# A change to a kernel

A Trainium2 kernel in Tile for eight cores. Each change is traced through the code before it is run; then its result is given, and at the end why.

## The reference

~~~python
import numpy as np
import jax
import jax.numpy as jnp
def _softmax(x, axis=-1):
    return jax.nn.softmax(x, axis=axis)
def _gelu(x):
    return jax.nn.gelu(x, approximate=True)
def _silu(x):
    return jax.nn.silu(x)
def _sigmoid(x):
    return jax.nn.sigmoid(x)
def _layernorm(x, axis=-1, eps=1e-05):
    m = jnp.mean(x, axis=axis, keepdims=True)
    v = jnp.var(x, axis=axis, keepdims=True)
    return (x - m) / jnp.sqrt(v + eps)
def _scatter_add(tgt, idx, src, axis=0):
    return tgt.at[idx].add(src)
def _segment_sum(src, seg, n):
    return jax.ops.segment_sum(src, seg, n)
kernel_name = 'mk_xattn_ffn_d1_seqx_r4_86066b'
def setup_float32(seed: int=0):
    np.random.seed(seed)
    _w = jnp.asarray
    def _rec_inputs():
        import jax
        import jax.numpy as jnp
        _rk = jax.random.key(0)
        x = 7.22e-05 + 1 * jax.random.normal(jax.random.fold_in(_rk, 1), (4, 512, 512), jnp.float32)
        _lenS = 512 - jax.random.randint(jax.random.fold_in(_rk, 7), (4,), 0, max(1, 512 // 4) + 1, jnp.int32)
        _lenS2 = 512 - jax.random.randint(jax.random.fold_in(_rk, 8), (4,), 0, max(1, 512 // 4) + 1, jnp.int32)
        _ctx_1024P = jax.random.normal(jax.random.fold_in(_rk, 11), (4, 16, 256), jnp.float32)
        _ctx_1024c = jax.random.dirichlet(jax.random.fold_in(_rk, 511), 0.3 * jnp.ones((16,), jnp.float32), (4, 512))
        _ctx_1024t = jnp.einsum('bsk,bkd->bsd', _ctx_1024c, _ctx_1024P)
        _ctx_1024t = _ctx_1024t * jax.lax.rsqrt(jnp.mean(jnp.square(_ctx_1024t)) + 1e-12) * 0.953939
        ctx_1024 = 2.81802e-05 + 1.00001 * (_ctx_1024t + 0.3 * jax.random.normal(jax.random.fold_in(_rk, 611), (4, 512, 256), jnp.float32))
        return (x, ctx_1024)
    x, ctx_1024 = _rec_inputs()
    def _L0_xattn_setup():
        import jax, jax.numpy as jnp
        import numpy as np
        key = jax.random.key(0)
        ks = jax.random.split(key, 6)
        B, L, N, C, D = (8, 128, 512, 256, 128)
        return {'teacher_logits': jax.random.normal(ks[0], (B, L, N), dtype=jnp.float32), 'teacher_features': jax.random.normal(ks[1], (B, N, C), dtype=jnp.float32), 'Wq': jax.random.normal(ks[2], (D, C), dtype=jnp.float32) * (1.0 / np.sqrt(C)), 'bq': jnp.zeros((D,), dtype=jnp.float32), 'Wk': jax.random.normal(ks[3], (D, C), dtype=jnp.float32) * (1.0 / np.sqrt(C)), 'bk': jnp.zeros((D,), dtype=jnp.float32)}
    _L0_xattn_all = _L0_xattn_setup()
    _L0_xattn_in = {k: v for k, v in _L0_xattn_all.items() if k in ('Wq', 'bq', 'Wk', 'bk')}
    del _L0_xattn_all
    def _L0_ffn_setup():
        import jax, jax.numpy as jnp
        import numpy as np
        EPS = 1e-08
        def _bit_quant(w):
            scale = jnp.maximum(jnp.mean(jnp.abs(w)), EPS)
            w_ternary = jnp.clip(jnp.round(w / scale), -1.0, 1.0)
            return w + jax.lax.stop_gradient(w_ternary - w)
        key = jax.random.key(0)
        k = jax.random.split(key, 5)
        emb, dff = (512, 2048)
        B, S = (4, 512)
        x = jax.random.normal(k[0], (B, S, emb), dtype=jnp.float32)
        w1 = jax.random.normal(k[1], (dff, emb), dtype=jnp.float32) * 0.02
        b1 = jax.random.normal(k[2], (dff,), dtype=jnp.float32) * 0.02
        w2 = jax.random.normal(k[3], (emb, dff), dtype=jnp.float32) * 0.02
        b2 = jax.random.normal(k[4], (emb,), dtype=jnp.float32) * 0.02
        return {'x': x, 'w1': w1, 'b1': b1, 'w2': w2, 'b2': b2}
    _L0_ffn_all = _L0_ffn_setup()
    _L0_ffn_in = {k: v for k, v in _L0_ffn_all.items() if k in ('w1', 'b1', 'w2', 'b2')}
    del _L0_ffn_all
    return {'x': x, 'ctx_1024': ctx_1024, 'L0_xattn_Wq': _L0_xattn_in['Wq'], 'L0_xattn_bq': _L0_xattn_in['bq'], 'L0_xattn_Wk': _L0_xattn_in['Wk'], 'L0_xattn_bk': _L0_xattn_in['bk'], 'L0_ffn_w1': _L0_ffn_in['w1'], 'L0_ffn_b1': _L0_ffn_in['b1'], 'L0_ffn_w2': _L0_ffn_in['w2'], 'L0_ffn_b2': _L0_ffn_in['b2']}
def reference_float32(x, ctx_1024, L0_xattn_Wq, L0_xattn_bq, L0_xattn_Wk, L0_xattn_bk, L0_ffn_w1, L0_ffn_b1, L0_ffn_w2, L0_ffn_b2):
    import jax
    import jax.numpy as jnp
    def _L0_xattn_ref(teacher_logits, teacher_features, Wq, bq, Wk, bk):
        import jax, jax.numpy as jnp
        import numpy as np
        query = jnp.einsum('bnc,dc->bnd', teacher_features, Wq) + bq
        key = jnp.einsum('bnc,dc->bnd', teacher_features, Wk) + bk
        energy = jnp.einsum('bnd,bmd->bnm', query, key)
        attention = jax.nn.softmax(energy, axis=-1)
        x_m = jnp.einsum('bln,bmn->blm', teacher_logits, attention)
        return x_m
    def _L0_ffn_ref(x, w1, b1, w2, b2):
        import jax, jax.numpy as jnp
        import numpy as np
        EPS = 1e-08
        def _bit_quant(w):
            scale = jnp.maximum(jnp.mean(jnp.abs(w)), EPS)
            w_ternary = jnp.clip(jnp.round(w / scale), -1.0, 1.0)
            return w + jax.lax.stop_gradient(w_ternary - w)
        w1q = _bit_quant(w1)
        w2q = _bit_quant(w2)
        h = jnp.einsum('bsd,fd->bsf', x, w1q) + b1
        h = jax.nn.gelu(h, approximate=False)
        return jnp.einsum('bsf,df->bsd', h, w2q) + b2
    x = x + _L0_xattn_ref(_layernorm(x, axis=-1), ctx_1024, L0_xattn_Wq, L0_xattn_bq, L0_xattn_Wk, L0_xattn_bk)
    x = x + _L0_ffn_ref(_layernorm(x, axis=-1), L0_ffn_w1, L0_ffn_b1, L0_ffn_w2, L0_ffn_b2)
    return x
_drawn_inputs = setup_float32
def setup_float32(seed=0):
    import zlib
    import numpy as np
    out = dict(_drawn_inputs(seed))
    spreads = {'L0_xattn_bq': (0.0, 0.1), 'L0_xattn_bk': (0.0, 2.0)}
    factors = {'L0_ffn_b1': 57.884, 'L0_ffn_b2': 64.0}
    for name, (base, spread) in spreads.items():
        noise = np.random.default_rng([zlib.crc32(name.encode()), seed]).standard_normal(out[name].shape)
        drawn = base * np.exp(spread * noise) if base else spread * noise
        out[name] = jnp.asarray(drawn.astype(out[name].dtype))
    for name, factor in factors.items():
        out[name] = (out[name] * factor).astype(out[name].dtype)
    return out
def setup_inputs():
    return {k: jnp.asarray(v).astype(jnp.bfloat16) for k, v in setup_float32(0).items()}
def reference(**inputs):
    out = reference_float32(**{k: v.astype(jnp.float32) for k, v in inputs.items()})
    return jax.tree.map(lambda v: v.astype(jnp.bfloat16), out)
~~~

## The kernel

This version passes the check below.

~~~python
from concourse import bass, mybir
from concourse.libnrt import PhysicalAddress, get_dma_mask_from_physical, logical_to_physical_core_id
from concourse.masks import make_identity
ALL = ("core_a", "core_b", "hbm")
BF = mybir.dt.bfloat16
F32 = mybir.dt.float32
ALU = mybir.AluOpType
ACTF = mybir.ActivationFunctionType
AX = mybir.AxisListType
ENG = mybir.EngineType
EPS = 1e-5
def input_shard_spec():
    return {
        "x": (("core_a", "core_b"), "hbm", None),
        "ctx_1024": (("core_a", "core_b"), None, None),
        "L0_ffn_w1": (ALL, None),
        "L0_ffn_w2": (None, ALL),
    }
def peer_phys(arm, rank):
    return logical_to_physical_core_id(arm.logical - arm.logical % 8 + rank, arm.node_id_4, trn_type="TRN2")
def route(arm, rank):
    phys = peer_phys(arm, rank)
    pa = PhysicalAddress.from_phys(phys, node_id=arm.node_id_4)
    return dict(pid=pa.pnc, routing_id=pa.rid, dma_engine_mask=get_dma_mask_from_physical(int(arm) % 128, phys))
def kernel(tc, ins, outs):
    nc = tc.nc
    G = [list(range(8))]
    x, ctx = ins["x"], ins["ctx_1024"]
    wq, wk = ins["L0_xattn_Wq"], ins["L0_xattn_Wk"]
    bq = ins["L0_xattn_bq"]
    w1, w2, b1, b2 = ins["L0_ffn_w1"], ins["L0_ffn_w2"], ins["L0_ffn_b1"], ins["L0_ffn_b2"]
    out = outs[0].rearrange("b s d -> (b s) d").rearrange("(r t p) d -> t p r d", t=2, p=128)
    V, A, P, T = nc.vector, nc.scalar, nc.gpsimd, nc.tensor
    CH = [(0, 0, 256), (0, 256, 512), (1, 0, 256), (1, 256, 512)]
    with tc.sbuf_pool(name="sb", bufs=1) as sb, tc.psum_pool(name="psw", bufs=1) as psw, tc.psum_pool(
        name="psz", bufs=2
    ) as psz, tc.psum_pool(name="ps", bufs=4) as psp, tc.manual_schedule():
        def bank(dt=F32):
            return psp.tile([128, 512 if dt == F32 else 1024], dt, name="bank", tag="bank")
        def zbank():
            return psz.tile([128, 512], F32, name="zbank", tag="zbank")
        def S(shape, dt, name):
            return sb.tile(shape, dt, name=name)
        c_sb, wqk = S([128, 4, 256], BF, "c_sb"), S([128, 2, 256], BF, "wqk")
        w1_sb, w2_sb, x_sb = S([128, 2, 512], BF, "w1_sb"), S([128, 4, 256], BF, "w2_sb"), S([128, 2, 512], BF, "x_sb")
        brow, bqs, b2_sb = S([16, 128], BF, "brow"), S([128, 1], BF, "bqs"), S([128, 512], BF, "b2_sb")
        zw = S([128, 128], BF, "zw")
        ident, nident = S([128, 128], BF, "ident"), S([128, 128], BF, "nident")
        scl = S([128, 128], F32, "scl")
        half = S([128, 2], F32, "half")
        tiny = S([128, 2], F32, "tiny")
        asum = [S([128, 1], F32, f"asum{w}") for w in range(2)]
        asall = [S([128, 8, 1], F32, f"asall{w}") for w in range(2)]
        W1 = [S([128, 8, 512], BF, f"W1_{j}") for j in range(2)]
        W2 = [S([128, 8, 512], BF, f"W2_{j}") for j in range(2)]
        aT = [S([128, 2, 4, 128], BF, f"aT{m}") for m in range(2)]
        ys = [S([128, 8, b - a], BF, f"ys{i}") for i, (t, a, b) in enumerate(CH)]
        A.dma_start(out=wqk[:, 0, :], in_=wq[:, :])
        A.dma_start(out=wqk[:, 1, :], in_=wk[:, :])
        cv = ctx[0].rearrange("(t p) c -> p t c", p=128)
        nc.sync.dma_start(out=c_sb[:, 0:2, :], in_=cv[:, 0:2, :])
        nc.sync.dma_start(out=c_sb[:, 2:4, :], in_=cv[:, 2:4, :])
        nc.sync.dma_start(out=x_sb[:], in_=x[0].rearrange("(t p) d -> p t d", p=128))
        nc.sync.dma_start(out=w1_sb[:], in_=w1.rearrange("(j p) d -> p j d", p=128))
        nc.sync.dma_start(out=w2_sb[:], in_=w2.rearrange("(o p) f -> p o f", p=128))
        nc.sync.dma_start(out=brow[:], in_=b1.rearrange("(t p) -> t p", p=128))
        nc.sync.dma_start(out=b2_sb[:], in_=b2.rearrange("(o p) -> o p", o=1).broadcast_to([128, 512]))
        V.memset(zw[:], 0.0)
        V.memset(tiny[:], 0.0)
        make_identity(nc, ident[:])
        P.dma_start(out=bqs[:], in_=bq.rearrange("(p o) -> p o", o=1))
        nel = 2048 * 512
        V.memset(scl[:], 0.5 / nel)
        V.memset(half[:], -0.5)
        V.tensor_scalar(out=nident[:], in0=ident[:], scalar1=-1.0, scalar2=None, op0=ALU.mult)
        A.activation(out=tiny[:, 1:2], in_=tiny[:, 0:1], func=ACTF.Exp)
        misc = psw.tile([128, 512], F32, name="misc")
        warm = psw.tile([128, 512], F32, name="warm")[:, 0:128]
        wkp, b1p = misc[:, 128:130], misc[:, 144:160]
        thp = [misc[:, 160:168], misc[:, 168:176]]
        def heat(n):
            for _ in range(n):
                T.matmul(warm, lhsT=zw[:], rhs=zw[:], start=True, stop=True)
        def tr(dst, src):
            T.transpose(out=dst, in_=src, identity=ident[:])
        with tc.collective(
            replica_groups=G,
            shared_outs=[t[:] for t in (*asall, *W1, *W2, *aT, *ys)],
            sems=9 + len(CH),
        ) as cc:
            s = cc.sems
            pat = "R p f -> S p R f"
            heat(19)
            ct = S([128, 2, 512], BF, "ct")
            ctp = bank(BF)
            ctv = ctp[:].rearrange("p (c n) -> p c n", c=2)
            def ctrans(h):
                for c in range(2):
                    for t in (2 * h, 2 * h + 1):
                        tr(ctv[:, c, t * 128 : (t + 1) * 128], c_sb[:, t, c * 128 : (c + 1) * 128])
                V.tensor_copy(out=ct[:, :, h * 256 : h * 256 + 256], in_=ctv[:, :, h * 256 : h * 256 + 256])
            ctrans(0)
            heat(1)
            mp, up = bank(), bank()
            msb = S([128, 2, 256], BF, "msb")
            for c in range(2):
                T.matmul(
                    mp[:, c * 256 : c * 256 + 256], lhsT=wqk[:, 0, c * 128 : (c + 1) * 128], rhs=wqk[:, 1, :],
                    start=True, stop=True,
                )
            A.copy(out=msb[:].rearrange("p c e -> p (c e)"), in_=mp[:])
            ctrans(1)
            heat(1)
            for c in range(2):
                T.matmul(
                    wkp[:, c : c + 1], lhsT=wqk[:, 1, c * 128 : (c + 1) * 128], rhs=bqs[:], start=True, stop=True
                )
            wkb = S([128, 2], F32, "wkb")
            V.tensor_copy(out=wkb[:], in_=wkp)
            heat(5)
            st = S([128, 2, 2, 6], F32, "st")
            mvx = S([128, 2, 2], F32, "mvx")
            V.bn_stats(out=st[:, 0, 0, :], in_=x_sb[:, 0, 0:256])
            V.bn_stats(out=st[:, 0, 1, :], in_=x_sb[:, 0, 256:512])
            for arm in tc.SwitchCoreId([ENG.PE]):
                h = arm.logical % 2
                for e_ in range(2):
                    for c in range(2):
                        T.matmul(
                            up[:, e_ * 256 : e_ * 256 + 256], lhsT=msb[:, c, e_ * 128 : (e_ + 1) * 128],
                            rhs=ct[:, c, h * 256 : h * 256 + 256], start=(c == 0), stop=(c == 1),
                        )
            junk = S([128, 1024], BF, "junk")
            def abs_sum(w, src):
                A.activation(out=junk[:], in_=src, func=ACTF.Abs, accum_out=asum[w][:])
            def exchange_sums(w):
                cc.remote_dma_broadcast_einops(asall[w][:], asum[w][:], remote_sem=s[w], repeat=pat)
                cc.wait_inc(s[w], 16, acquire=[asall[w][:]])
            uT = S([128, 2, 2, 128], BF, "uT")
            upv = up[:].rearrange("p (e m q) -> p m e q", e=2, m=2)
            V.bn_stats(out=st[:, 1, 0, :], in_=x_sb[:, 1, 0:256])
            for m in range(2):
                V.tensor_tensor(
                    out=uT[:, m], in0=upv[:, m],
                    in1=wkb[:].rearrange("p (e o) -> p e o", o=1).broadcast_to([128, 2, 128]), op=ALU.add,
                )
            V.bn_stats(out=st[:, 1, 1, :], in_=x_sb[:, 1, 256:512])
            abs_sum(0, w1_sb[:].rearrange("p j d -> p (j d)"))
            exchange_sums(0)
            xtp = bank(BF)
            xT = S([128, 4, 256], BF, "xT")
            for n in range(4):
                for t in range(2):
                    tr(xtp[:, n * 256 + t * 128 : n * 256 + (t + 1) * 128], x_sb[:, t, n * 128 : (n + 1) * 128])
            A.copy(out=xT[:].rearrange("p n l -> p (n l)"), in_=xtp[:])
            e = [zbank(), zbank()]
            for m in range(2):
                for c in range(2):
                    T.matmul(e[m][:], lhsT=uT[:, m, c, :], rhs=ct[:, c, :], start=(c == 0), stop=(c == 1))
            nmax, ssum, rsum = S([128, 2], F32, "nmax"), S([128, 2], F32, "ssum"), S([128, 2], F32, "rsum")
            pe_ = [S([128, 512], BF, f"pe{m}") for m in range(2)]
            pn = [S([128, 512], BF, f"pn{m}") for m in range(2)]
            pT = [S([128, 4, 128], BF, f"pT{m}") for m in range(2)]
            for m in range(2):
                V.tensor_reduce(out=nmax[:, m : m + 1], in_=e[m][:], axis=AX.X, op=ALU.max, negate=True)
                A.activation(
                    out=pe_[m][:], in_=e[m][:], func=ACTF.Exp, bias=nmax[:, m : m + 1], scale=1.0,
                    accum_out=ssum[:, m : m + 1],
                )
            abs_sum(1, w2_sb[:].rearrange("p o f -> p (o f)"))
            T.matmul(b1p, lhsT=brow[:], rhs=ident[0:16, 0:16], start=True, stop=True)
            b1T = S([128, 16], F32, "b1T")
            for t in range(2):
                V.bn_aggr(out=mvx[:, t, :], in_=st[:, t])
            vx, rx, sx = S([128, 2], F32, "vx"), S([128, 2], F32, "rx"), S([128, 2], F32, "sx")
            ex, nb = S([128, 2], F32, "ex"), S([128, 2], F32, "nb")
            V.tensor_scalar(out=vx[:], in0=mvx[:, :, 1], scalar1=EPS, scalar2=None, op0=ALU.add)
            P.tensor_tensor(out=rx[:], in0=vx[:], in1=half[:], op=ALU.pow)
            heat(14)
            th = [S([128, 1], F32, f"th{w}") for w in range(2)]
            def thresholds(w):
                T.matmul(thp[w], lhsT=scl[:], rhs=asall[w][:].rearrange("p r c -> p (r c)"), start=True, stop=True)
                tr_ = S([128, 1], F32, f"tr{w}")
                V.tensor_reduce(out=tr_[:], in_=thp[w], axis=AX.X, op=ALU.add)
                V.tensor_scalar(out=th[w][:], in0=tr_[:], scalar1=0.5e-8, scalar2=None, op0=ALU.max)
            def norm(m):
                V.reciprocal(out=rsum[:, m : m + 1], in_=ssum[:, m : m + 1])
                V.tensor_scalar(out=pn[m][:], in0=pe_[m][:], scalar1=rsum[:, m : m + 1], scalar2=None, op0=ALU.mult)
            ptp = bank(BF)
            def ptrans(m):
                for n in range(4):
                    tr(ptp[:, (m * 4 + n) * 128 : (m * 4 + n + 1) * 128], pn[m][:, n * 128 : (n + 1) * 128])
                V.tensor_copy(
                    out=pT[m][:].rearrange("p n m -> p (n m)"), in_=ptp[:, m * 512 : m * 512 + 512]
                )
            gl = [[S([128, 1024], BF, f"gl{w}{i}") for i in range(2)] for w in range(2)]
            q = [[S([128, 512], BF, f"q{w}_{j}") for j in range(2)] for w in range(2)]
            raw = [w1_sb[:].rearrange("p j d -> p (j d)"), w2_sb[:].rearrange("p o f -> p (o f)")]
            def qgt(w):
                V.tensor_scalar(out=gl[w][0][:], in0=raw[w], scalar1=th[w][:], scalar2=None, op0=ALU.is_gt)
            def qlt(w):
                V.tensor_scalar(
                    out=gl[w][1][:], in0=raw[w], scalar1=-1.0, scalar2=th[w][:], op0=ALU.mult, op1=ALU.is_gt
                )
            def qtrans(w, j):
                qp = bank()
                for k in range(4):
                    c0 = (j * 4 + k) * 128 if w == 0 else (k * 2 + j) * 128
                    for i, idn in enumerate((ident, nident)):
                        T.matmul(
                            qp[:, k * 128 : (k + 1) * 128], lhsT=gl[w][i][:, c0 : c0 + 128], rhs=idn[:],
                            start=(i == 0), stop=(i == 1),
                        )
                return qp
            def wsend(dst, src, sem):
                cc.remote_dma_broadcast_einops(dst[:], src[:], remote_sem=sem, repeat=pat)
                cc.wait_inc(sem, 16, acquire=[dst[:]])
            norm(0)
            thresholds(0)
            norm(1)
            ptrans(0)
            heat(4)
            ptrans(1)
            V.tensor_tensor(out=sx[:], in0=vx[:], in1=rx[:], op=ALU.mult)
            xs = [S([128, 512], BF, f"xs{t}") for t in range(2)]
            A.mul(out=xs[0][:], in_=x_sb[:, 0, :], mul=sx[:, 0:1])
            V.tensor_scalar(out=xs[1][:], in0=x_sb[:, 1, :], scalar1=sx[:, 1:2], scalar2=None, op0=ALU.mult)
            for arm in tc.SwitchCoreId([ENG.Pool]):
                me = arm.logical % 8
                for m in range(2):
                    dst = aT[m][:, me % 2]
                    cc.remote_dma(dst, pT[m][:], remote_sem=s[6 + m], local_sem=s[8], **route(arm, me ^ 1))
                    cc.remote_dma(dst, pT[m][:], remote_sem=s[6 + m], local_sem=s[8], **route(arm, me))
            for m in range(2):
                cc.wait_inc(s[6 + m], 32, acquire=[aT[m][:]])
            exchange_sums(1)
            qgt(0)
            qlt(0)
            heat(12)
            for j in range(2):
                qp = qtrans(0, j)
                A.copy(out=q[0][j][:], in_=qp[:])
                wsend(W1[j], q[0][j], s[2 + j])
            A.activation(out=tiny[:, 1:2], in_=tiny[:, 0:1], func=ACTF.Gelu)
            V.tensor_scalar(out=ex[:], in0=vx[:], scalar1=EPS, scalar2=None, op0=ALU.mult)
            V.tensor_tensor(out=nb[:], in0=mvx[:, :, 0], in1=rx[:], op=ALU.mult)
            V.tensor_copy(out=b1T[:], in_=b1p)
            heat(4)
            z = [zbank(), zbank()]
            stz = S([128, 2, 2, 6], F32, "stz")
            mvz, rz, nmz = S([128, 2, 2], F32, "mvz"), S([128, 2], F32, "rz"), S([128, 2], F32, "nmz")
            zc = [S([128, 512], BF, f"zc{t}") for t in range(2)]
            dz = [S([128, 128], BF, f"dz{t}") for t in range(2)]
            xnT = [S([128, 4, 128], BF, f"xnT{t}") for t in range(2)]
            def zview(t, m):
                return z[t][:].rearrange("p (h g c) -> p h g c", h=2, g=2)[:, :, m, :]
            def zmm(t, m):
                for n in range(4):
                    T.matmul(
                        zview(t, m), lhsT=xT[:, n, t * 128 : (t + 1) * 128], rhs=aT[m][:, :, n, :],
                        start=False, stop=(n == 3 and m == 1), skip_group_check=True,
                    )
            for t in range(2):
                T.matmul(z[t][:], lhsT=ident[:], rhs=xs[t][:], start=True, stop=False, skip_group_check=True)
            for t in range(2):
                zmm(t, 0)
            heat(3)
            for t in range(2):
                zmm(t, 1)
            def ln_head(t):
                if t == 0:
                    V.bn_stats(out=stz[:, t, 0, :], in_=z[t][:])
                V.bn_aggr(out=mvz[:, t, :], in_=stz[:, t, 0, :])
                V.tensor_tensor(out=rz[:, t : t + 1], in0=mvz[:, t, 1:2], in1=ex[:, t : t + 1], op=ALU.add)
                P.tensor_tensor(out=rz[:, t : t + 1], in0=rz[:, t : t + 1], in1=half[:, 0:1], op=ALU.pow)
                V.tensor_scalar(out=nmz[:, t : t + 1], in0=mvz[:, t, 0:1], scalar1=-1.0, scalar2=None, op0=ALU.mult)
                A.activation(out=zc[t][:], in_=z[t][:], func=ACTF.Identity, bias=nmz[:, t : t + 1], scale=1.0)
            def ln_tail(t):
                V.tensor_scalar(out=dz[t][:], in0=ident[:], scalar1=rz[:, t : t + 1], scalar2=None, op0=ALU.mult)
                heat(24 if t == 0 else 0)
                tp = bank()
                for k in range(4):
                    T.matmul(
                        tp[:, k * 128 : (k + 1) * 128], lhsT=zc[t][:, k * 128 : (k + 1) * 128], rhs=dz[t][:],
                        start=True, stop=True,
                    )
                o = xnT[t][:].rearrange("p k l -> p (k l)")
                if t == 0:
                    V.tensor_copy(out=o[:, 0:256], in_=tp[:, 0:256])
                    A.copy(out=o[:, 256:512], in_=tp[:, 256:512])
                else:
                    V.tensor_copy(out=o, in_=tp[:])
            ln_head(0)
            V.bn_stats(out=stz[:, 1, 0, :], in_=z[1][:])
            ln_tail(0)
            ln_head(1)
            thresholds(1)
            qgt(1)
            hT = S([128, 2, 16, 128], BF, "hT")
            def mm1(t, j, halves=(0, 1)):
                for g in halves:
                    hp = bank()
                    for i in range(4):
                        r = g * 4 + i
                        for k in range(4):
                            T.matmul(
                                hp[:, i * 128 : (i + 1) * 128], lhsT=W1[j][:, r, k * 128 : (k + 1) * 128],
                                rhs=xnT[t][:, k, :], start=(k == 0), stop=(k == 3),
                            )
                    for i in range(4):
                        r = g * 4 + i
                        A.activation(
                            out=hT[:, t, j * 8 + r, :], in_=hp[:, i * 128 : (i + 1) * 128], func=ACTF.Gelu,
                            bias=b1T[:, r * 2 + j : r * 2 + j + 1], scale=1.0,
                        )
            def mm2(c, j):
                t, a, b = CH[c]
                for r in range(8):
                    T.matmul(
                        y[c][:, 0 : b - a], lhsT=hT[:, t, j * 8 + r, :], rhs=W2[j][:, r, a:b],
                        start=(j == 0 and r == 0), stop=(j == 1 and r == 7),
                    )
            def addy(c):
                t, a, b = CH[c]
                V.tensor_add(out=ys[c][:, 0], in0=y[c][:, 0 : b - a], in1=x1b[:, t, a:b])
            def emit(cs):
                for arm in tc.SwitchCoreId([ENG.Pool, ENG.SP]):
                    me = arm.logical % 8
                    for c in cs:
                        t, a, b = CH[c]
                        if me:
                            cc.remote_dma(ys[c][:, me], ys[c][:, 0], remote_sem=s[9 + c], **route(arm, 0))
                        else:
                            n = sum(
                                get_dma_mask_from_physical(peer_phys(arm, r), int(arm) % 128).bit_count()
                                for r in range(1, 8)
                            )
                            cc.wait_inc(s[9 + c], n, acquire=[ys[c][:, 1:8]])
                            nc.sync.dma_start(out=out[t][:, :, a:b], in_=ys[c][:])
            def qsend(j):
                qp = qtrans(1, j)
                V.tensor_copy(out=q[1][j][:], in_=qp[:])
                wsend(W2[j], q[1][j], s[4 + j])
            mm1(0, 0, (0,))
            ln_tail(1)
            qlt(1)
            mm1(0, 0, (1,))
            qsend(0)
            mm1(1, 0, (0,))
            qsend(1)
            cc.wait_inc(s[8], 64, acquire_for_writing=[pT[0][:], pT[1][:]], block_collective=True)
            x1b = S([128, 2, 512], F32, "x1b")
            b2m = S([128, 2, 512], F32, "b2m")
            for t in range(2):
                V.tensor_scalar(
                    out=b2m[:, t, :], in0=b2_sb[:], scalar1=nb[:, t : t + 1], scalar2=None, op0=ALU.subtract
                )
                V.scalar_tensor_tensor(
                    out=x1b[:, t, :], in0=z[t][:], scalar=rx[:, t : t + 1], in1=b2m[:, t, :], op0=ALU.mult, op1=ALU.add
                )
            mm1(1, 0, (1,))
            mm1(0, 1)
            y = [zbank(), zbank()]
            mm2(0, 0)
            mm2(1, 0)
            mm1(1, 1, (0,))
            mm2(0, 1)
            addy(0)
            mm1(1, 1, (1,))
            mm2(1, 1)
            addy(1)
            emit((0, 1))
            y += [bank(), bank()]
            mm2(2, 0)
            mm2(2, 1)
            addy(2)
            mm2(3, 0)
            mm2(3, 1)
            addy(3)
            emit((2, 3))
~~~

## The check

Each version is built for the chip and then run in the instruction-level simulator with its race detector on. The run must end, and the outputs must be finite and agree with the reference within bounds. A version can fail by a data race, a semaphore race, a deadlock, NaN or inf, wrong values, a read of memory that it has not written, or a refusal by the build. The simulator fills memory that was never written with NaN and refuses most reads of bytes that still belong to an earlier tile. Tile gives a tile its slot at its first write; tiles of one tag take their slots in the order in which the code first writes them, while other ready work may be reordered; a deadlock over slots is found when the kernel is built.

## Change 1, to the kernel above

~~~diff
--- before.py
+++ after.py
@@ -32,13 +32,9 @@
     out = outs[0].rearrange("b s d -> (b s) d").rearrange("(r t p) d -> t p r d", t=2, p=128)
     V, A, P, T = nc.vector, nc.scalar, nc.gpsimd, nc.tensor
     CH = [(0, 0, 256), (0, 256, 512), (1, 0, 256), (1, 256, 512)]
-    with tc.sbuf_pool(name="sb", bufs=1) as sb, tc.psum_pool(name="psw", bufs=1) as psw, tc.psum_pool(
-        name="psz", bufs=2
-    ) as psz, tc.psum_pool(name="ps", bufs=4) as psp, tc.manual_schedule():
-        def bank(dt=F32):
-            return psp.tile([128, 512 if dt == F32 else 1024], dt, name="bank", tag="bank")
-        def zbank():
-            return psz.tile([128, 512], F32, name="zbank", tag="zbank")
+    with tc.sbuf_pool(name="sb", bufs=1) as sb, tc.psum_pool(name="ps", bufs=1) as psp, tc.manual_schedule():
+        def bank(i, dt=F32):
+            return psp.tile([128, 512 if dt == F32 else 1024], dt, name=f"bank{i}", tag=f"bank{i}")
         def S(shape, dt, name):
             return sb.tile(shape, dt, name=name)
         c_sb, wqk = S([128, 4, 256], BF, "c_sb"), S([128, 2, 256], BF, "wqk")
@@ -51,7 +47,8 @@
         tiny = S([128, 2], F32, "tiny")
         asum = [S([128, 1], F32, f"asum{w}") for w in range(2)]
         asall = [S([128, 8, 1], F32, f"asall{w}") for w in range(2)]
-        W1 = [S([128, 8, 512], BF, f"W1_{j}") for j in range(2)]
+        W1h = [S([128, 8, 256], BF, f"W1h_{i}") for i in range(2)]
+        W1 = [None, S([128, 8, 512], BF, "W1_1")]
         W2 = [S([128, 8, 512], BF, f"W2_{j}") for j in range(2)]
         aT = [S([128, 2, 4, 128], BF, f"aT{m}") for m in range(2)]
         ys = [S([128, 8, b - a], BF, f"ys{i}") for i, (t, a, b) in enumerate(CH)]
@@ -74,8 +71,8 @@
         V.memset(half[:], -0.5)
         V.tensor_scalar(out=nident[:], in0=ident[:], scalar1=-1.0, scalar2=None, op0=ALU.mult)
         A.activation(out=tiny[:, 1:2], in_=tiny[:, 0:1], func=ACTF.Exp)
-        misc = psw.tile([128, 512], F32, name="misc")
-        warm = psw.tile([128, 512], F32, name="warm")[:, 0:128]
+        misc = bank(7)
+        warm = bank(6)[:, 0:128]
         wkp, b1p = misc[:, 128:130], misc[:, 144:160]
         thp = [misc[:, 160:168], misc[:, 168:176]]
         def heat(n):
@@ -85,14 +82,14 @@
             T.transpose(out=dst, in_=src, identity=ident[:])
         with tc.collective(
             replica_groups=G,
-            shared_outs=[t[:] for t in (*asall, *W1, *W2, *aT, *ys)],
-            sems=9 + len(CH),
+            shared_outs=[t[:] for t in (*asall, *W1h, W1[1], *W2, *aT, *ys)],
+            sems=11 + len(CH),
         ) as cc:
             s = cc.sems
             pat = "R p f -> S p R f"
             heat(19)
             ct = S([128, 2, 512], BF, "ct")
-            ctp = bank(BF)
+            ctp = bank(0, BF)
             ctv = ctp[:].rearrange("p (c n) -> p c n", c=2)
             def ctrans(h):
                 for c in range(2):
@@ -100,24 +97,22 @@
                         tr(ctv[:, c, t * 128 : (t + 1) * 128], c_sb[:, t, c * 128 : (c + 1) * 128])
                 V.tensor_copy(out=ct[:, :, h * 256 : h * 256 + 256], in_=ctv[:, :, h * 256 : h * 256 + 256])
             ctrans(0)
-            heat(1)
-            mp, up = bank(), bank()
-            msb = S([128, 2, 256], BF, "msb")
+            heat(2)
+            ctrans(1)
+            mp, up = [bank(1), bank(2)], bank(3)
+            msb = [S([128, 256], BF, f"msb{c}") for c in range(2)]
             for c in range(2):
                 T.matmul(
-                    mp[:, c * 256 : c * 256 + 256], lhsT=wqk[:, 0, c * 128 : (c + 1) * 128], rhs=wqk[:, 1, :],
-                    start=True, stop=True,
-                )
-            A.copy(out=msb[:].rearrange("p c e -> p (c e)"), in_=mp[:])
-            ctrans(1)
-            heat(1)
+                    mp[c][:, 0:256], lhsT=wqk[:, 0, c * 128 : (c + 1) * 128], rhs=wqk[:, 1, :], start=True, stop=True
+                )
+                (A.copy, V.tensor_copy)[c](out=msb[c][:], in_=mp[c][:, 0:256])
             for c in range(2):
                 T.matmul(
                     wkp[:, c : c + 1], lhsT=wqk[:, 1, c * 128 : (c + 1) * 128], rhs=bqs[:], start=True, stop=True
                 )
             wkb = S([128, 2], F32, "wkb")
             V.tensor_copy(out=wkb[:], in_=wkp)
-            heat(5)
+            heat(4)
             st = S([128, 2, 2, 6], F32, "st")
             mvx = S([128, 2, 2], F32, "mvx")
             V.bn_stats(out=st[:, 0, 0, :], in_=x_sb[:, 0, 0:256])
@@ -127,7 +122,7 @@
                 for e_ in range(2):
                     for c in range(2):
                         T.matmul(
-                            up[:, e_ * 256 : e_ * 256 + 256], lhsT=msb[:, c, e_ * 128 : (e_ + 1) * 128],
+                            up[:, e_ * 256 : e_ * 256 + 256], lhsT=msb[c][:, e_ * 128 : (e_ + 1) * 128],
                             rhs=ct[:, c, h * 256 : h * 256 + 256], start=(c == 0), stop=(c == 1),
                         )
             junk = S([128, 1024], BF, "junk")
@@ -138,22 +133,21 @@
                 cc.wait_inc(s[w], 16, acquire=[asall[w][:]])
             uT = S([128, 2, 2, 128], BF, "uT")
             upv = up[:].rearrange("p (e m q) -> p m e q", e=2, m=2)
-            V.bn_stats(out=st[:, 1, 0, :], in_=x_sb[:, 1, 0:256])
             for m in range(2):
                 V.tensor_tensor(
                     out=uT[:, m], in0=upv[:, m],
                     in1=wkb[:].rearrange("p (e o) -> p e o", o=1).broadcast_to([128, 2, 128]), op=ALU.add,
                 )
-            V.bn_stats(out=st[:, 1, 1, :], in_=x_sb[:, 1, 256:512])
+            V.bn_stats(out=st[:, 1, 0, :], in_=x_sb[:, 1, 0:256])
             abs_sum(0, w1_sb[:].rearrange("p j d -> p (j d)"))
             exchange_sums(0)
-            xtp = bank(BF)
+            xtp = bank(4, BF)
             xT = S([128, 4, 256], BF, "xT")
             for n in range(4):
                 for t in range(2):
                     tr(xtp[:, n * 256 + t * 128 : n * 256 + (t + 1) * 128], x_sb[:, t, n * 128 : (n + 1) * 128])
             A.copy(out=xT[:].rearrange("p n l -> p (n l)"), in_=xtp[:])
-            e = [zbank(), zbank()]
+            e = [bank(0), bank(1)]
             for m in range(2):
                 for c in range(2):
                     T.matmul(e[m][:], lhsT=uT[:, m, c, :], rhs=ct[:, c, :], start=(c == 0), stop=(c == 1))
@@ -167,15 +161,9 @@
                     out=pe_[m][:], in_=e[m][:], func=ACTF.Exp, bias=nmax[:, m : m + 1], scale=1.0,
                     accum_out=ssum[:, m : m + 1],
                 )
-            abs_sum(1, w2_sb[:].rearrange("p o f -> p (o f)"))
+            V.bn_stats(out=st[:, 1, 1, :], in_=x_sb[:, 1, 256:512])
             T.matmul(b1p, lhsT=brow[:], rhs=ident[0:16, 0:16], start=True, stop=True)
             b1T = S([128, 16], F32, "b1T")
-            for t in range(2):
-                V.bn_aggr(out=mvx[:, t, :], in_=st[:, t])
-            vx, rx, sx = S([128, 2], F32, "vx"), S([128, 2], F32, "rx"), S([128, 2], F32, "sx")
-            ex, nb = S([128, 2], F32, "ex"), S([128, 2], F32, "nb")
-            V.tensor_scalar(out=vx[:], in0=mvx[:, :, 1], scalar1=EPS, scalar2=None, op0=ALU.add)
-            P.tensor_tensor(out=rx[:], in0=vx[:], in1=half[:], op=ALU.pow)
             heat(14)
             th = [S([128, 1], F32, f"th{w}") for w in range(2)]
             def thresholds(w):
@@ -186,13 +174,11 @@
             def norm(m):
                 V.reciprocal(out=rsum[:, m : m + 1], in_=ssum[:, m : m + 1])
                 V.tensor_scalar(out=pn[m][:], in0=pe_[m][:], scalar1=rsum[:, m : m + 1], scalar2=None, op0=ALU.mult)
-            ptp = bank(BF)
             def ptrans(m):
+                ptp = bank(2 + m, BF)
                 for n in range(4):
-                    tr(ptp[:, (m * 4 + n) * 128 : (m * 4 + n + 1) * 128], pn[m][:, n * 128 : (n + 1) * 128])
-                V.tensor_copy(
-                    out=pT[m][:].rearrange("p n m -> p (n m)"), in_=ptp[:, m * 512 : m * 512 + 512]
-                )
+                    tr(ptp[:, n * 128 : (n + 1) * 128], pn[m][:, n * 128 : (n + 1) * 128])
+                (V.tensor_copy, A.copy)[m](out=pT[m][:].rearrange("p n m -> p (n m)"), in_=ptp[:, 0:512])
             gl = [[S([128, 1024], BF, f"gl{w}{i}") for i in range(2)] for w in range(2)]
             q = [[S([128, 512], BF, f"q{w}_{j}") for j in range(2)] for w in range(2)]
             raw = [w1_sb[:].rearrange("p j d -> p (j d)"), w2_sb[:].rearrange("p o f -> p (o f)")]
@@ -202,8 +188,8 @@
                 V.tensor_scalar(
                     out=gl[w][1][:], in0=raw[w], scalar1=-1.0, scalar2=th[w][:], op0=ALU.mult, op1=ALU.is_gt
                 )
-            def qtrans(w, j):
-                qp = bank()
+            def qtrans(w, j, b):
+                qp = bank(b)
                 for k in range(4):
                     c0 = (j * 4 + k) * 128 if w == 0 else (k * 2 + j) * 128
                     for i, idn in enumerate((ident, nident)):
@@ -216,15 +202,16 @@
                 cc.remote_dma_broadcast_einops(dst[:], src[:], remote_sem=sem, repeat=pat)
                 cc.wait_inc(sem, 16, acquire=[dst[:]])
             norm(0)
-            thresholds(0)
             norm(1)
             ptrans(0)
-            heat(4)
+            for t in range(2):
+                V.bn_aggr(out=mvx[:, t, :], in_=st[:, t])
+            vx, rx, sx = S([128, 2], F32, "vx"), S([128, 2], F32, "rx"), S([128, 2], F32, "sx")
+            ex, nb = S([128, 2], F32, "ex"), S([128, 2], F32, "nb")
+            V.tensor_scalar(out=vx[:], in0=mvx[:, :, 1], scalar1=EPS, scalar2=None, op0=ALU.add)
+            P.tensor_tensor(out=rx[:], in0=vx[:], in1=half[:], op=ALU.pow)
+            heat(3)
             ptrans(1)
-            V.tensor_tensor(out=sx[:], in0=vx[:], in1=rx[:], op=ALU.mult)
-            xs = [S([128, 512], BF, f"xs{t}") for t in range(2)]
-            A.mul(out=xs[0][:], in_=x_sb[:, 0, :], mul=sx[:, 0:1])
-            V.tensor_scalar(out=xs[1][:], in0=x_sb[:, 1, :], scalar1=sx[:, 1:2], scalar2=None, op0=ALU.mult)
             for arm in tc.SwitchCoreId([ENG.Pool]):
                 me = arm.logical % 8
                 for m in range(2):
@@ -233,84 +220,105 @@
                     cc.remote_dma(dst, pT[m][:], remote_sem=s[6 + m], local_sem=s[8], **route(arm, me))
             for m in range(2):
                 cc.wait_inc(s[6 + m], 32, acquire=[aT[m][:]])
-            exchange_sums(1)
+            thresholds(0)
             qgt(0)
             qlt(0)
-            heat(12)
-            for j in range(2):
-                qp = qtrans(0, j)
+            V.tensor_tensor(out=sx[:], in0=vx[:], in1=rx[:], op=ALU.mult)
+            xs = [S([128, 512], BF, f"xs{t}") for t in range(2)]
+            for t in range(2):
+                V.tensor_scalar(out=xs[t][:], in0=x_sb[:, t, :], scalar1=sx[:, t : t + 1], scalar2=None, op0=ALU.mult)
+            heat(8)
+            def qsend1(j):
+                qp = qtrans(0, j, 4 + j)
                 A.copy(out=q[0][j][:], in_=qp[:])
-                wsend(W1[j], q[0][j], s[2 + j])
-            A.activation(out=tiny[:, 1:2], in_=tiny[:, 0:1], func=ACTF.Gelu)
+                if j == 0:
+                    for i in range(2):
+                        wsend(W1h[i], q[0][0][:, i * 256 : i * 256 + 256], s[9 + i])
+                else:
+                    wsend(W1[1], q[0][1], s[3])
             V.tensor_scalar(out=ex[:], in0=vx[:], scalar1=EPS, scalar2=None, op0=ALU.mult)
             V.tensor_tensor(out=nb[:], in0=mvx[:, :, 0], in1=rx[:], op=ALU.mult)
             V.tensor_copy(out=b1T[:], in_=b1p)
-            heat(4)
-            z = [zbank(), zbank()]
+            z = [[bank(0), bank(2)], [bank(1), bank(3)]]
             stz = S([128, 2, 2, 6], F32, "stz")
             mvz, rz, nmz = S([128, 2, 2], F32, "mvz"), S([128, 2], F32, "rz"), S([128, 2], F32, "nmz")
             zc = [S([128, 512], BF, f"zc{t}") for t in range(2)]
             dz = [S([128, 128], BF, f"dz{t}") for t in range(2)]
-            xnT = [S([128, 4, 128], BF, f"xnT{t}") for t in range(2)]
-            def zview(t, m):
-                return z[t][:].rearrange("p (h g c) -> p h g c", h=2, g=2)[:, :, m, :]
+            xnT = [[S([128, 2, 128], BF, f"xnT{t}{i}") for i in range(2)] for t in range(2)]
+            def mcols(ap, m):
+                return ap.rearrange("p (h g c) -> p h g c", h=2, g=2)[:, :, m, :]
+            def zv(t, m):
+                return z[t][m][:, 0:256].rearrange("p (h c) -> p h c", h=2)
             def zmm(t, m):
+                T.matmul(zv(t, m), lhsT=ident[:], rhs=mcols(xs[t][:], m), start=True, stop=False)
                 for n in range(4):
                     T.matmul(
-                        zview(t, m), lhsT=xT[:, n, t * 128 : (t + 1) * 128], rhs=aT[m][:, :, n, :],
-                        start=False, stop=(n == 3 and m == 1), skip_group_check=True,
-                    )
-            for t in range(2):
-                T.matmul(z[t][:], lhsT=ident[:], rhs=xs[t][:], start=True, stop=False, skip_group_check=True)
-            for t in range(2):
-                zmm(t, 0)
-            heat(3)
-            for t in range(2):
-                zmm(t, 1)
+                        zv(t, m), lhsT=xT[:, n, t * 128 : (t + 1) * 128], rhs=aT[m][:, :, n, :],
+                        start=False, stop=(n == 3),
+                    )
+            def bnz(t, m):
+                V.bn_stats(out=stz[:, t, m, :], in_=z[t][m][:, 0:256])
             def ln_head(t):
-                if t == 0:
-                    V.bn_stats(out=stz[:, t, 0, :], in_=z[t][:])
-                V.bn_aggr(out=mvz[:, t, :], in_=stz[:, t, 0, :])
+                V.bn_aggr(out=mvz[:, t, :], in_=stz[:, t])
                 V.tensor_tensor(out=rz[:, t : t + 1], in0=mvz[:, t, 1:2], in1=ex[:, t : t + 1], op=ALU.add)
                 P.tensor_tensor(out=rz[:, t : t + 1], in0=rz[:, t : t + 1], in1=half[:, 0:1], op=ALU.pow)
                 V.tensor_scalar(out=nmz[:, t : t + 1], in0=mvz[:, t, 0:1], scalar1=-1.0, scalar2=None, op0=ALU.mult)
-                A.activation(out=zc[t][:], in_=z[t][:], func=ACTF.Identity, bias=nmz[:, t : t + 1], scale=1.0)
+                for m in range(2):
+                    A.activation(
+                        out=mcols(zc[t][:], m), in_=zv(t, m), func=ACTF.Identity, bias=nmz[:, t : t + 1], scale=1.0
+                    )
             def ln_tail(t):
                 V.tensor_scalar(out=dz[t][:], in0=ident[:], scalar1=rz[:, t : t + 1], scalar2=None, op0=ALU.mult)
-                heat(24 if t == 0 else 0)
-                tp = bank()
+                heat(20 if t == 0 else 0)
+                tp = [bank(4), bank(5)]
                 for k in range(4):
                     T.matmul(
-                        tp[:, k * 128 : (k + 1) * 128], lhsT=zc[t][:, k * 128 : (k + 1) * 128], rhs=dz[t][:],
-                        start=True, stop=True,
-                    )
-                o = xnT[t][:].rearrange("p k l -> p (k l)")
-                if t == 0:
-                    V.tensor_copy(out=o[:, 0:256], in_=tp[:, 0:256])
-                    A.copy(out=o[:, 256:512], in_=tp[:, 256:512])
-                else:
-                    V.tensor_copy(out=o, in_=tp[:])
+                        tp[k // 2][:, k % 2 * 128 : (k % 2 + 1) * 128], lhsT=zc[t][:, k * 128 : (k + 1) * 128],
+                        rhs=dz[t][:], start=True, stop=True,
+                    )
+                for i in range(2):
+                    (V.tensor_copy if i == 0 or t == 1 else A.copy)(
+                        out=xnT[t][i][:].rearrange("p k l -> p (k l)"), in_=tp[i][:, 0:256]
+                    )
+            zmm(0, 0)
+            qsend1(0)
+            zmm(1, 0)
+            zmm(0, 1)
+            zmm(1, 1)
+            qsend1(1)
+            abs_sum(1, w2_sb[:].rearrange("p o f -> p (o f)"))
+            exchange_sums(1)
+            A.activation(out=tiny[:, 1:2], in_=tiny[:, 0:1], func=ACTF.Gelu)
+            bnz(0, 0)
+            bnz(1, 0)
+            bnz(0, 1)
             ln_head(0)
-            V.bn_stats(out=stz[:, 1, 0, :], in_=z[1][:])
+            bnz(1, 1)
             ln_tail(0)
             ln_head(1)
             thresholds(1)
             qgt(1)
             hT = S([128, 2, 16, 128], BF, "hT")
-            def mm1(t, j, halves=(0, 1)):
-                for g in halves:
-                    hp = bank()
-                    for i in range(4):
-                        r = g * 4 + i
-                        for k in range(4):
-                            T.matmul(
-                                hp[:, i * 128 : (i + 1) * 128], lhsT=W1[j][:, r, k * 128 : (k + 1) * 128],
-                                rhs=xnT[t][:, k, :], start=(k == 0), stop=(k == 3),
-                            )
-                    for i in range(4):
-                        r = g * 4 + i
+            def w1t(j, r, k):
+                if j == 0:
+                    return W1h[k // 2][:, r, k % 2 * 128 : (k % 2 + 1) * 128]
+                return W1[1][:, r, k * 128 : (k + 1) * 128]
+            def mm1(t, j, gs, banks, split=False):
+                hp = [bank(b) for b in banks]
+                for ks in ((0, 1), (2, 3)) if split else ((0, 1, 2, 3),):
+                    for i, g in enumerate(gs):
+                        for r in range(4):
+                            for k in ks:
+                                T.matmul(
+                                    hp[i][:, r * 128 : (r + 1) * 128], lhsT=w1t(j, g * 4 + r, k),
+                                    rhs=xnT[t][k // 2][:, k % 2, :], start=(k == 0), stop=(k == 3),
+                                    skip_group_check=True,
+                                )
+                for i, g in enumerate(gs):
+                    for q_ in range(4):
+                        r = g * 4 + q_
                         A.activation(
-                            out=hT[:, t, j * 8 + r, :], in_=hp[:, i * 128 : (i + 1) * 128], func=ACTF.Gelu,
+                            out=hT[:, t, j * 8 + r, :], in_=hp[i][:, q_ * 128 : (q_ + 1) * 128], func=ACTF.Gelu,
                             bias=b1T[:, r * 2 + j : r * 2 + j + 1], scale=1.0,
                         )
             def mm2(c, j):
@@ -329,25 +337,25 @@
                     for c in cs:
                         t, a, b = CH[c]
                         if me:
-                            cc.remote_dma(ys[c][:, me], ys[c][:, 0], remote_sem=s[9 + c], **route(arm, 0))
+                            cc.remote_dma(ys[c][:, me], ys[c][:, 0], remote_sem=s[11 + c], **route(arm, 0))
                         else:
                             n = sum(
                                 get_dma_mask_from_physical(peer_phys(arm, r), int(arm) % 128).bit_count()
                                 for r in range(1, 8)
                             )
-                            cc.wait_inc(s[9 + c], n, acquire=[ys[c][:, 1:8]])
+                            cc.wait_inc(s[11 + c], n, acquire=[ys[c][:, 1:8]])
                             nc.sync.dma_start(out=out[t][:, :, a:b], in_=ys[c][:])
-            def qsend(j):
-                qp = qtrans(1, j)
+            def qsend2(j, b):
+                qp = qtrans(1, j, b)
                 V.tensor_copy(out=q[1][j][:], in_=qp[:])
                 wsend(W2[j], q[1][j], s[4 + j])
-            mm1(0, 0, (0,))
+            mm1(0, 0, (0, 1), (6, 7), split=True)
             ln_tail(1)
             qlt(1)
-            mm1(0, 0, (1,))
-            qsend(0)
-            mm1(1, 0, (0,))
-            qsend(1)
+            mm1(1, 0, (0,), (5,))
+            qsend2(0, 4)
+            mm1(1, 0, (1,), (6,))
+            qsend2(1, 7)
             cc.wait_inc(s[8], 64, acquire_for_writing=[pT[0][:], pT[1][:]], block_collective=True)
             x1b = S([128, 2, 512], F32, "x1b")
             b2m = S([128, 2, 512], F32, "b2m")
@@ -355,22 +363,24 @@
                 V.tensor_scalar(
                     out=b2m[:, t, :], in0=b2_sb[:], scalar1=nb[:, t : t + 1], scalar2=None, op0=ALU.subtract
                 )
-                V.scalar_tensor_tensor(
-                    out=x1b[:, t, :], in0=z[t][:], scalar=rx[:, t : t + 1], in1=b2m[:, t, :], op0=ALU.mult, op1=ALU.add
-                )
-            mm1(1, 0, (1,))
-            mm1(0, 1)
-            y = [zbank(), zbank()]
+                for m in range(2):
+                    V.scalar_tensor_tensor(
+                        out=mcols(x1b[:, t, :], m), in0=zv(t, m), scalar=rx[:, t : t + 1],
+                        in1=mcols(b2m[:, t, :], m), op0=ALU.mult, op1=ALU.add,
+                    )
+            mm1(0, 1, (0,), (5,))
+            mm1(0, 1, (1,), (4,))
+            y = [bank(0), bank(2)]
             mm2(0, 0)
             mm2(1, 0)
-            mm1(1, 1, (0,))
+            mm1(1, 1, (0,), (6,))
             mm2(0, 1)
             addy(0)
-            mm1(1, 1, (1,))
+            mm1(1, 1, (1,), (5,))
             mm2(1, 1)
             addy(1)
             emit((0, 1))
-            y += [bank(), bank()]
+            y += [bank(1), bank(3)]
             mm2(2, 0)
             mm2(2, 1)
             addy(2)
~~~

### Trace

1. Hunks in order.
 - Pools: three PSUM pools become one, `bufs=1`, tags `bank0` to `bank7`.
 - `W1[0]` becomes `W1h[0..1]`, each [128,8,256].
 - `misc` is bank 7, `warm` is bank 6.
 - Semaphores go from 13 to 15; `s[9]`, `s[10]` serve `W1h`, and `s[11+c]` serve `ys`.
 - `mp` is split over banks 1 and 2, `msb` into two tiles, `up` is bank 3.
 - `bn_stats`, `bn_aggr`, `vx`, `rx` and `abs_sum(1)` move later.
 - `ptp` is bank 2+m; `pT[1]` is copied by the scalar engine.
 - `thresholds(0)` and `exchange_sums(1)` move; `qsend1` appears.
 - `z` is split into four half-used banks 0, 2, 1, 3, with new `mcols`/`zv`; `xnT` is split.
 - `mm1` takes banks and a `split` flag.
 - `qsend2`, `x1b` and the `y` banks change.

2. PSUM space: eight tags, one slot each. A tile is 512 fp32 or 1024 bf16, which is 2 KiB. That makes 16 KiB per partition, exactly the eight banks, so it fits.

3. Can the slot order on one-buffer tags lock up? The tenants run as follows.
 - bank0: `ctp`, `e[0]`, `z[0][0]`, `y[0]`.
 - bank1: `mp[0]`, `e[1]`, `z[1][0]`, `y[2]`.
 - bank2: `mp[1]`, `ptp` 0, `z[0][1]`, `y[1]`.
 - bank3: `up`, `ptp` 1, `z[1][1]`, `y[3]`.
 - bank4: `xtp`, `qp` of `qsend1(0)`, `tp[0]` for t=0, `tp[0]` for t=1, `qp` of `qsend2(0,4)`, then `mm1(0,1,(1,),(4,))`.
 - bank5: `qp` of `qsend1(1)`, `tp[1]` twice, then `mm1` at (1,0,(0,)), (0,1,(0,)) and (1,1,(1,)).
 - bank6: `warm`, then `mm1` three times.
 - bank7: `misc`, `mm1(0,0)`, then `qsend2(1,7)`.
 Is `warm` used after `mm1(0,0)` takes bank 6? The last heat that issues anything is `heat(20 if t == 0 else 0)` in `ln_tail(0)`; `ln_tail(1)` issues none. Is `misc` read after bank 7 is taken? Its last use is `thresholds(1)`, ahead of `mm1(0, 0, (0, 1), (6, 7), split=True)`, and `V.tensor_copy(out=b1T[:], in_=b1p)` is earlier still. `z` is last read by `scalar_tensor_tensor` into `x1b`, ahead of `y = [bank(0), bank(2)]`. Every old tenant's last reader stands before its successor's first write.

4. Semaphores. `wsend(W1h[i], q[0][0][:, i * 256 : i * 256 + 256], s[9 + i])` increments and waits by 16 on two distinct semaphores; `W1[1]` uses `s[3]`; `ys` uses `s[11]` to `s[14]`, the last index for 15. `s[2]` is idle. The wait of 64 on `s[8]` still matches four transfers at 16 each from `pT`. No two streams share a count.

5. Cross-core waiting: TensorE meets `zmm(0, 0)`, which needs `aT[0]`, before `qsend1(0)`. The peer's `pT` needs only its softmax and transposes, not anyone's `W1h`. No cycle arises in the printed lines; how `wait_inc` is placed on a queue is not printed.

6. Moved reads. `rx` is written by `P.tensor_tensor(out=rx[:]...)` after both `bn_aggr`, whose four `st` cells are all written earlier, the last by the moved `V.bn_stats(out=st[:, 1, 1, :]...)`. `sx`, `ex` and `nb` follow. `thresholds(0)` follows `exchange_sums(0)`, and `thresholds(1)` follows the moved `exchange_sums(1)`. The Pool operands are all SBUF.

7. The `z` split: each `zmm(t,m)` begins with an identity matmul, `start=True`, into columns 0:256 of its own bank, as [128,2,128], and `mcols(xs, m)` and `aT[m][:, :, n, :]` have that shape too. Four `start=False` matmuls follow at once on the same columns. One group per bank, so nothing clears it midway. `bnz` fills `stz[:, t, m]` for two 256-wide halves, and `bn_aggr` takes both; column order does not matter to a mean and variance. `mcols(zc)` puts the columns back in order.

8. `ln_tail`: `tp[k // 2][:, k % 2 * 128 ...]` gives k=0,1 to bank 4 and k=2,3 to bank 5, each a single `start=True, stop=True` matmul. Nothing accumulates, so clearing the neighbour's bits costs nothing. `xnT[t][i]` gets both halves.

9. `mm1` with `split=True`. For t=0, j=0: `hp` is [bank 6, bank 7], and the outer loop is ks=(0,1), then (2,3). Does the first pass survive to the second? By the Trainium skill's page on PSUM, a `first_mm` matmul clears the written-bits of the whole 2 KiB bank on the quadrants it writes, not only of its own columns. The output here has 128 partitions, so all quadrants are cleared. The library's `start=(k == 0)` plays that flag's part.
 - Bank 6, r=0: k=0 starts on columns 0:128, k=1 adds. Bits are set on 0:128.
 - r=1: k=0 starts on 128:256 and clears the bank's bits, 0:128 among them; k=1 adds.
 - r=2 likewise clears 0:256.
 - r=3: k=0 clears 0:384; k=1 adds. Now only 384:512 has bits set.
 - Bank 7 goes the same way for i=1.

10. Second pass, ks=(2,3), all `start=False`. Bank 6, r=0, k=2: bits on 0:128 are clear, so the data is overwritten and the k=0,1 sum is lost; k=3 then adds to k=2. The same for r=1 and r=2. For r=3 the bits stand, and all four terms add up. The data stays finite, and `skip_group_check=True` on this matmul asks for its group check to be omitted.

11. Is the loss repaired elsewhere? The activation reads `hp[i][:, q_ * 128 ...]` straight into `hT[:, 0, r, :]`, r = 0 to 7. No other line writes those cells. So r = 0,1,2,4,5,6 of j=0, t=0 hold gelu of only half the contraction over 512 features. That is 6 of 16 hidden blocks for the first 128 rows of every core. With normalised inputs and ternary weights of unit size, the missing half is a large part of each pre-activation, and `mm2` sums these blocks over unit ternary weights.

12. The unsplit calls use ks=(0,1,2,3) per r, so each column group closes before the next start; these are sound. `w1t` picks `W1h[k // 2]` columns `k % 2 * 128`, matching the halves sent. In `x1b`, only `zv` is a PSUM tensor input; `mcols(b2m)` is SBUF, so the operand rule is met.

13. Weighing: no lock, race, unwritten read or refusal shows in the printed lines. The certain fault is `mm1(0, 0, (0, 1), (6, 7), split=True)`, where later starts in a bank clear the bits of open groups and the second pass overwrites their partial sums. The order is fixed on TensorE, so it happens on every schedule. Forecast: the run should end with finite but wrong output in the t=0 rows.

Verdict before the run: it gives wrong values (chance of passing: 4 in 100).

### Result

The version gave wrong values.

~~~text
AssertionError: relative error 2.873537e-01 > 2e-2
assert 0.28735367740767026 < 0.02
~~~

## Trying a fix

Steps 9 to 11 found this fault: the relative error 2.873537e-01 against 2e-2 fits six of sixteen blocks in the t=0 rows losing half their contraction. A repair needs one start per bank in split mode, so that the bits of every open group survive into pass (2, 3).

~~~diff
--- before.py
+++ after.py
@@ -312,5 +312,5 @@
                                 T.matmul(
                                     hp[i][:, r * 128 : (r + 1) * 128], lhsT=w1t(j, g * 4 + r, k),
-                                    rhs=xnT[t][k // 2][:, k % 2, :], start=(k == 0), stop=(k == 3),
+                                    rhs=xnT[t][k // 2][:, k % 2, :], start=(k == 0 and (r == 0 or not split)), stop=(k == 3),
                                     skip_group_check=True,
                                 )
~~~

In each of banks 6 and 7, r=0, k=0 clears all bits first. The k=0 matmuls of r=1 to 3 find their own columns clear and overwrite them; every later term adds, the second pass included. Unsplit calls keep their flags, and banks and counts are unchanged. The risk is a second numerical fault behind the first. The size of the error is about what the lost halves alone should give, so a pass is likely. Chance of passing: 93 in 100.

The patched version passed the check.

The pass confirms that the extra starts caused the wrong values; the patched version was not run on a chip. The patch cures the fault and gives up neither the split pass nor any overlap. Putting `ks` back inside the loop over `r` would mend it too, at the cost of the split. "The size of the error is about what the lost halves alone should give" rests on no printed arithmetic.

## Why change 1 failed

The deciding rule is the Trainium skill's, on its PSUM page: a first-flag matmul clears the written-bits of the whole bank on the quadrants written. Before the change k ran innermost in `mm1`, so each group closed before the next start. One clear per bank with disjoint columns is an idiom the page names. A chip would be harmed too: the page measured the loss on trn2, with no error raised (this kernel on a chip: not run).

The trace in hindsight. The forecast was right, and by the real cause. Steps 9 and 10 decided it, and step 11's count of blocks recounts correctly. One step is false. Step 4 says "No two streams share a count", but `s[6 + m]` takes two senders (16 + 16 = 32), `s[8]` four transfers (64), and `s[11 + c]` seven senders on core 0. It does no harm, since each wait asks for the full total. Step 5 left open how `wait_inc` sits on a queue; in this kernel it declares a count and itself holds no engine, except with `block_collective=True`, which makes it a Pool wait. The pass of the patched version settles, as far as the check goes, the slot order, the moved reads and the `z` split. No second fault was named.

To carry over. When a contraction loop is split so that several column groups of one PSUM bank stay open, list the written-bits after each start: of those open groups, only the first matmul issued in that bank and quadrant may carry the start flag. A `skip_group_check=True` added in the same edit is a reason to do that by hand.
